# A change to a kernel

A Trainium2 kernel in raw Bass. Each change is traced through the code before it is run; then its result is given, and at the end why.

## The inputs

From the reference program:

~~~python
kernel_name = 'mk_macaron_d2_jaxref_r8_13ceb9'
~~~

The reference program's inputs, by name, type and shape:

~~~text
L0_attn_x: float32 [8, 256, 128]
L0_attn_w_qkv: float32 [384, 128]
L0_attn_b_qkv: float32 [384]
L0_attn_w_lepe: float32 [128, 1, 3]
L0_attn_b_lepe: float32 [128]
L0_ffn_router_w: float32 [64, 128]
L0_ffn_w_gate: float32 [64, 128, 96]
L0_ffn_w_up: float32 [64, 128, 96]
L0_ffn_w_down: float32 [64, 96, 128]
L0_ffn_ws_gate_up: float32 [128, 192]
L0_ffn_ws_down: float32 [96, 128]
L1_attn_Wq: float32 [128, 1024]
L1_attn_bq: float32 [1024]
L1_attn_Wk: float32 [128, 1024]
L1_attn_Wv: float32 [128, 1024]
L1_attn_Wproj: float32 [1024, 128]
L1_attn_bproj: float32 [128]
L1_attn_Wr: float32 [128, 160]
L1_attn_br: float32 [160]
L1_attn_b_nd: float32 [10, 128]
L1_ffn_Wg: float32 [128, 8]
L1_ffn_bg: float32 [8]
L1_ffn_W1: float32 [8, 128, 512]
L1_ffn_b1: float32 [8, 512]
L1_ffn_W2: float32 [8, 512, 128]
L1_ffn_b2: float32 [8, 128]
~~~

## The kernel

This version passes the check below. Parts that the changes do not touch are left out, as marked.

~~~python
from contextlib import ExitStack
import numpy as np
import concourse.bass as bass
from concourse import mybir
F32 = mybir.dt.float32
BF16 = mybir.dt.bfloat16
F16 = mybir.dt.float16
I32 = mybir.dt.int32
F32R = mybir.dt.float32r
ALU = mybir.AluOpType
ACT = mybir.ActivationFunctionType
AX = mybir.AxisListType
ds = bass.ds
P = 128
BATCH = 8
SEQ = 256
TOKENS = BATCH * SEQ
TILES = TOKENS // P
# ... lines 19 to 21 left out
E1, F1 = 8, 512
FC1 = F1 // P
H1, D1, NB1, SPAN = 16, 64, 10, 128
CH = H1 // 2
RH = 8
# ... lines 27 to 31 left out
    def on(self, ins):
        self.n += 1
        ins.then_inc(self.sem, 1)
        return self.n
class Core:
# ... lines 37 to 44 stand in the diff
        s = self.sem_ctx.enter_context(self.nc.semaphore(name))
        self.stage_sems.append(s)
        return s
    def indirect(self, totals):
        own = [(self.indirect_sems[i], self.indirect_counts[i]) for i in range(len(totals))]
        for i, n in enumerate(totals):
            self.indirect_counts[i] += n
        return own
    def wait_input(self, eng, q):
        eng.wait_ge(self.input_loaded[q], 16)
class Front:
    K, ROW, REGION = 2, 132, TOKENS
    group = 4
    groups = TILES // group
    SPANS = (slice(0, group), slice(group, TILES))
    ABSENT, TAKEN = -3.0e38, 3.0e38
    NOWHERE = 1 << 20
    PASSES = 2 * TOKENS // P + E1 - 1
    TILES_OUT = E1 * TOKENS // P + E1 - 1
    def __init__(self, core, name, ctx, w, fills):
        nc = core.nc
        sb = lambda n, s, d=F32: ctx.enter_context(nc.sbuf_tensor(f"{name}_{n}", s, d))
        sem = lambda n: core.sem(f"{name}_{n}")
        K, group = self.K, self.group
        self.core, self.w, self.fills = core, w, fills
        self.slots_dram = fills.slots_dram
        self.rows = sb("rows", [P, self.groups, K, group, self.ROW])
        self.xnT = sb("xnT", [P, group * P])
# ... lines 73 to 83 left out
        self.top = sb("top", [P, group, 8])
        self.repl = sb("repl", [P, group, 2 * E1])
        self.most = sb("most", [P, TILES])
        self.sel = sb("sel", [P, TILES, E1], BF16)
        self.run = sb("run", [P, self.groups + 1, E1], BF16)
# ... lines 89 to 91 left out
        self.both = sb("both", [P, TILES])
        self.where = sb("where", [P, K, TILES])
        self.slot = sb("slot", [P, K, TILES], I32)
# ... lines 95 to 105 left out
        self.numbered = sem("numbered")
        self.sel_ready = sem("sel_ready")
        self.run_ready = sem("run_ready")
        self.ranked = sem("ranked")
        self.slots_ready = sem("slots_ready")
# ... lines 111 to 117 stand in the diff
    def tiles(self, g):
        return slice(self.group * g, self.group * g + self.group)
    def fill(self, pool):
        pool.memset(self.logit[:, :, E1:2 * E1], self.ABSENT).then_inc(self.absent_filled, 1)
        pool.iota(self.offset[:, :], [[self.REGION, E1]], base=0, channel_multiplier=0,
                  allow_small_or_imprecise_dtypes=True).then_inc(self.offset_filled, 1)
    def number(self, pool, g):
        K, G = self.K, self.group
        rows = self.rows[:, g, :, :, :]
        pool.iota(rows[:, :, :, P:P + 1].rearrange("p k t n -> p k (t n)").bitcast(I32), [[1, K], [K, G]],
                  base=K * G * g, channel_multiplier=K * TILES).then_inc(self.numbered, 1)
        pool.memset(rows[:, :, :, P + 1:self.ROW], 0.0).then_inc(self.numbered, 1)
    def scatter(self, pool, g):
        for k in range(self.K):
            for t in range(self.group):
                at = self.slot[:, k, self.group * g + t:self.group * g + t + 1]
# ... lines 134 to 140 stand in the diff
            last = pe.transpose(out[:, P * t:P * t + P], self.rows[:, g, 0, t, 0:P], self.core.ident[:, :])
        return last
    def logits(self, pe, g, out):
        pe.wait_ge(self.loaded, 32)
        pe.wait_ge(self.xnT_ready, g + 1)
        for t in range(self.group):
# ... lines 147 to 149 left out
    def rank(self, pe, g, out):
        G, core = self.group, self.core
        flat = self.sel[:, self.tiles(g), :].rearrange("p t e -> p (t e)")
        each = lambda ap: ap.unsqueeze(1).to_broadcast([ap.shape[0], G, E1])
        pe.wait_ge(self.sel_ready, g + 1)
        pe.matmul(out[:, 0:G * E1], core.tri[:, :], flat, start=True, stop=False, skip_group_check=True)
        for d in range(1, G):
            pe.matmul(out[:, E1 * d:G * E1], core.ones[:, :], flat[:, 0:E1 * (G - d)], start=False, stop=False,
                      skip_group_check=True)
        if g:
            pe.wait_ge(self.run_ready, g)
            pe.matmul(out[:, 0:G * E1], core.ones[:, :], each(self.run[:, g, :]), start=False, stop=False,
                      skip_group_check=True)
        pe.wait_ge(self.offset_filled, 1)
        return pe.matmul(out[:, 0:G * E1], core.ones[0:1, :], each(self.offset[:, :]), start=False, stop=True,
                         skip_group_check=True)
    def route(self, dve, step, g, ps):
        K, G, tiles = self.K, self.group, self.tiles(g)
# ... lines 168 to 170 left out
        step(dve.tensor_tensor(self.logit[:, tiles, 0:E1], ps[:, 0:G * E1].rearrange("p (t e) -> p t e", e=E1),
                               self.bg[:, :].unsqueeze(1).to_broadcast([P, G, E1]), ALU.add))
# ... lines 173 to 176 left out
        step(dve.memset(self.top[:, :, K:8], self.ABSENT))
# ... lines 178 to 180 left out
        step(dve.tensor_scalar(self.sel[:, tiles, :], self.repl[:, :, 0:E1], 1.0e38, None, ALU.is_gt))
        dve.sem_inc(self.sel_ready, 1)
    def count(self, dve, step, g):
        if g:
            step(dve.tensor_reduce(self.new[:, :], self.sel[:, self.tiles(g), :].rearrange("p t e -> p e t"), AX.X,
                                   ALU.add))
            step(dve.tensor_tensor(self.run[:, g + 1, :], self.run[:, g, :], self.new[:, :], ALU.add))
        else:
            step(dve.tensor_reduce(self.new[:, :], self.sel[:, self.tiles(g), :].rearrange("p t e -> p e t"), AX.X,
                                   ALU.add))
            step(dve.tensor_copy(self.run[:, 1, :], self.new[:, :]))
        dve.sem_inc(self.run_ready, 1)
# ... lines 193 to 200 left out
    def deviation(self, act, h):
        if not h:
            act.activation(self.unused[:, 0:1], self.core.ones[:, 0:1], ACT.Sqrt)
        half = self.SPANS[h]
        act.wait_ge(self.var_ready, h + 1)
        act.activation(self.std[:, half], self.ve[:, half], ACT.Sqrt).then_inc(self.std_ready, 1)
    def statistics(self, dve, step, h):
        half = self.SPANS[h]
# ... lines 209 to 214 left out
        dve.tensor_scalar(self.ve[:, half], self.mean_var[:, half, 1], EPS, None, ALU.add).then_inc(self.var_ready, 1)
    def root(self, dve, step, h):
        half = self.SPANS[h]
# ... lines 218 to 236 left out
    def double(self, act, g):
        act.wait_ge(self.xn_ready, self.group * (g + 1))
        act.activation(self.rows[:, g, 1, :, 0:P], self.rows[:, g, 0, :, 0:P], ACT.Copy).then_inc(self.rows_doubled, 1)
class Early:
    GH = RH // 2
# ... lines 242 to 245 left out
        self.core = core
# ... lines 247 to 255 left out
        sb = lambda n, s, d=F32: ctx.enter_context(self.core.nc.sbuf_tensor(f"early_{n}", s, d))
# ... lines 257 to 266 left out
        sb = lambda n, s: ctx.enter_context(self.core.nc.sbuf_tensor(f"early_raw_{n}", s, F32))
# ... lines 268 to 277 left out
    def write_pads(self, sp):
        sp.wait_ge(self.pad_filled, 1)
        for s in range(2):
            for q in range(2):
                rows = self.z[s][q].ap().rearrange("(p h n) -> p h n", h=H1, n=ZW)
                for side in ((2 * SPAN,), (0, 2 * SPAN))[q]:
                    sp.dma_start(rows[:, :, side:side + SPAN],
                                 self.pad[:, :].unsqueeze(1).to_broadcast([P, H1, SPAN])).then_inc(self.pads_written, 16)
# ... lines 286 to 295 left out
    def sync(self, sp):
# ... lines 297 to 301 left out
        sp.dma_start(self.bp_row[:, :], w["bproj"].unsqueeze(0).to_broadcast([P, P])).then_inc(self.loaded, 16)
# ... lines 303 to 314 left out
    def rest(self, eng, i):
        raw, parts = self.cuts[i]
        if not i:
            eng.wait_ge(self.loaded, self.LOADS * 16)
            eng.tensor_scalar(self.bq[:, 1, :], self.bq[:, 0, :], -float(D1) ** -0.5, None, ALU.mult).then_inc(self.prepared, 1)
        eng.wait_ge(self.w_high, i + 1)
        rest_part(eng, parts[1], raw, parts[0]).then_inc(self.w_rest, 1)
class Ahead:
    def __init__(self, core):
        self.core = core
# ... lines 325 to 329 left out
        sb = lambda n, s, d=F32: ctx.enter_context(self.core.nc.sbuf_tensor(f"ahead_{n}", s, d))
# ... lines 331 to 347 left out
    def sync(self, sp):
        w = self.w
        sp.dma_start(self.bqkv[:, :, :], w["b_qkv"].unsqueeze(0).to_broadcast([P, 3, P])).then_inc(self.loaded, 16)
        sp.dma_start(self.wqkv[:, :, :], w["w_qkv"]).then_inc(self.loaded, 16)
        sp.dma_start(self.taps[:, :, :], w["w_lepe"].unsqueeze(0).to_broadcast([P, P, 3])).then_inc(self.loaded, 16)
        sp.dma_start(self.lepe_bias[:, :, :], w["b_lepe"].unsqueeze(0).to_broadcast([P, P, 1])).then_inc(self.loaded, 16)
        sp.dma_start(self.cos[:, :, :], w["rope_cos"]).then_inc(self.loaded, 16)
        sp.dma_start(self.sin[:, :, :], w["rope_sin"]).then_inc(self.loaded, 16)
    def step(self, pool, ins):
        pool.wait_ge(self.steps.sem, self.steps.on(ins))
    def constants(self, pool):
# ... lines 359 to 364 left out
        groups = self.head[:, :].rearrange("p (g j) -> p g j", j=HG)
# ... lines 366 to 392 left out
class Fills:
# ... lines 394 to 405 left out
    def sync(self, sp):
        sp.wait_ge(self.empty_filled, 2)
        source = self.empty[:, :, :].rearrange("p a n -> p (a n)").unsqueeze(1)
        for slots in self.slots:
            sp.dma_start(slots[1:1 + P * self.PER, :].rearrange("(p r a) n -> p r (a n)", p=P, a=self.ROWS),
                         source.to_broadcast([P, self.PER // self.ROWS, self.ROWS * Front.ROW])).then_inc(self.emptied, 16)
# ... lines 412 to 417 left out
def wait_sent(eng, sent, n):
    sem, before = sent
    eng.wait_ge(sem, before + n)
def bcast(ap, n):
    return ap.unsqueeze(len(ap.shape)).to_broadcast(list(ap.shape) + [n])
def constants(core):
    nc, ctx = core.nc, core.ctx
    core.x = ctx.enter_context(nc.sbuf_tensor("x", [P, TILES, P], F32))
    core.ident = ctx.enter_context(nc.sbuf_tensor("ident", [P, P], F32))
    core.identb = ctx.enter_context(nc.sbuf_tensor("identb", [P, P], BF16))
    core.tri = ctx.enter_context(nc.sbuf_tensor("tri", [P, P], BF16))
    core.before = ctx.enter_context(nc.sbuf_tensor("before", [P, P], BF16))
    core.ones = ctx.enter_context(nc.sbuf_tensor("ones", [P, P], BF16))
    core.psum = ctx.enter_context(nc.psum_tensor("psum", [P, 8, 512], F32))
    core.bank = [core.psum[:, i, :] for i in range(8)]
    core.const_filled = core.sem("const_filled")
    core.const_ready = core.sem("const_ready")
    def pool(eng):
# ... lines 436 to 439 left out
        eng.memset(core.ones[:, :], 1.0).then_inc(core.const_ready, 1)
# ... lines 441 to 449 left out
    def __init__(self, core, ctx, name, xn=None, padded=False):
        nc = core.nc
        self.core, self.padded = core, padded
        sb = lambda n, s, d=F32: ctx.enter_context(nc.sbuf_tensor(f"{name}_{n}", s, d))
# ... lines 454 to 475 left out
        def step(ins):
            dve.wait_ge(c.sem, c.on(ins))
# ... lines 478 to 523 left out
class QuarterNorm(LayerNorm):
    def __init__(self, core, ctx, name, banks, padded=False):
        super().__init__(core, ctx, name, padded=padded)
        nc = core.nc
        sb = lambda n: ctx.enter_context(nc.sbuf_tensor(f"{name}_{n}", [P, TILES], F32))
# ... lines 529 to 532 left out
    def step(self, dve, ins):
        dve.wait_ge(self.steps.sem, self.steps.on(ins))
# ... lines 535 to 538 left out
    def moments_of(self, dve, first, end):
        own = slice(first, end)
# ... lines 541 to 543 left out
        dve.tensor_scalar(self.ve[:, own], self.mean_var[:, own, 1], EPS, None, ALU.add).then_inc(self.var_ready, 1)
    def roots(self, dve, first, end, n):
        own = slice(first, end)
# ... lines 547 to 552 left out
    def guess(self, dve, first, end, n):
        own = slice(first, end)
        half, rstd = self.newton[:, own].bitcast(I32), self.rstd[:, own].bitcast(I32)
        dve.wait_ge(self.var_ready, n)
        self.step(dve, dve.tensor_scalar(half, self.ve[:, own].bitcast(I32), 1, None, ALU.logical_shift_right))
        self.step(dve, dve.tensor_scalar(rstd, half, -1.0, float(0x5F3759DF), ALU.mult, ALU.add))
    def refine(self, pool, step, first, end):
        own = slice(first, end)
        rstd, t, ve = self.rstd[:, own], self.newton[:, own], self.ve[:, own]
# ... lines 562 to 566 left out
    def shifts(self, dve, first, end):
        own = slice(first, end)
        dve.scalar_tensor_tensor(self.shift[:, own], self.mean_var[:, own, 0], -1.0, self.rstd[:, own], ALU.mult,
# ... lines 570 to 583 left out
    return pe.matmul(out, lhs[0], rhs[0], start=False, stop=stop)
def mixture_one(core, name, ctx, w):
    nc = core.nc
    sb = lambda n, s, d=F32: ctx.enter_context(nc.sbuf_tensor(f"{name}_{n}", s, d))
    bank = core.bank
# ... lines 589 to 599 stand in the diff
    FULL = TOKENS // SLOTS
    fill = sb("fill", [P, FULL])
    full = sb("full", [P, E1, FULL])
    cmp = sb("cmp", [P, E1, E1])
    tiles_of = sb("tiles_of", [P, E1])
    gap = sb("gap", [P, E1])
# ... lines 606 to 611 stand in the diff
    tile_sum = sb("tile_sum", [P, PASSES])
    tile_skip = sb("tile_skip", [P, PASSES])
    tile_at = sb("tile_at", [1, PASSES], I32)
    tile_expert = sb("tile_expert", [1, PASSES], I32)
    ex = sb("ex", [P, TILES, E1])
# ... lines 617 to 619 left out
    weight = sb("weight", [P, K, TILES])
    OUT, B2, B1 = F1, 2 * F1, 2 * F1 + P
    ALL = B1 + FC1
    w_all = sb("w_all", [P, E1, ALL])
    wt = [sb(f"wt{i}", [P, ALL]) for i in range(WBUF)]
    xin = sb("xin", [P, PASSES, ROW])
    xT = sb("xT", [P, 2, SLOTS])
    hT = sb("hT", [P, 2, FC1, SLOTS])
# ... lines 628 to 634 stand in the diff
    chain = sem("chain")
    counted = sem("counted")
    at_ready = sem("at_ready")
# ... lines 638 to 646 stand in the diff
    weight_ready = sem("weight_ready")
    x_loaded = [sem(f"x_loaded{i}") for i in range(len(GROUPS))]
    x_turned = sem("x_turned")
    xT_ready = sem("xT_ready")
    h_done = sem("h_done")
# ... lines 652 to 656 left out
    early = core.early if name == "f1" else None
    def sync(sp):
# ... lines 659 to 663 left out
        sp.dma_start(w_all[:, :, B2:B1], w["b2"].unsqueeze(0).to_broadcast([P, E1, P])).then_inc(w_loaded, 16)
        sp.dma_start(w_all[:, :, B1:ALL], w["b1"]).then_inc(w_loaded, 16)
        if early:
            early.sync(sp)
        regions = fr.slots_dram[1:1 + Front.TILES_OUT * SLOTS, :].rearrange("(a p) n -> p a n", p=P)
        def number(i):
            return sp.value_load(tile_at[0:1, i:i + 1], min_val=0, max_val=Front.TILES_OUT - 1)
        def read(first, end, numbers):
            for g, (a, b) in enumerate(GROUPS):
# ... lines 673 to 686 stand in the diff
        for q in range(4):
            sp.dma_start(back[:, 4 * q:4 * q + 4, :, :], rows_back[:, 4 * q:4 * q + 4, :, :]).then_inc(back_loaded[q], 16)
        if name == "g1":
            for q in range(4):
                sp.wait_ge(x_final, q + 1)
                sp.dma_start(core.out_rows[:, 4 * q:4 * q + 4, :], core.x[:, 4 * q:4 * q + 4, :]).then_inc(core.stored, 16)
    def gpsimd(pool):
        if early:
            early.gpsimd(pool)
        fr.fill(pool)
        for g in range(fr.groups):
            fr.number(pool, g)
        pool.memset(lower[:, :, :], 1.0).then_inc(lower_filled, 1)
        pool.iota(fill[:, :], [[SLOTS, FULL]], base=0, channel_multiplier=0,
                  allow_small_or_imprecise_dtypes=True).then_inc(lower_ready, 1)
        pool.iota(tile_number[:, :], [[1, PASSES]], base=0, channel_multiplier=0,
                  allow_small_or_imprecise_dtypes=True).then_inc(lower_ready, 1)
        pool.memset(taken[:, E1:E1 + 1], 0.0).then_inc(lower_ready, 1)
        pool.wait_ge(lower_filled, 1)
        pool.affine_select(out=lower[:, :, :], in_=lower[:, :, :], compare_op=ALU.is_gt, fill=0.0,
                           base=0, pattern=[[1, E1], [-1, E1]], channel_multiplier=0).then_inc(lower_ready, 1)
        fr.fills.wait(pool)
        pool.wait_ge(fr.numbered, 2 * fr.groups)
        for g in range(fr.groups):
# ... lines 711 to 713 left out
        for i in range(PASSES):
            pool.wait_ge(y_ready, i + 1)
            pool.indirect_dma_start(back_dram[:, :],
                                    bass.IndirectOffsetOnAxis(ap=xin[:, i, P:P + 1].bitcast(I32), axis=0),
                                    y[i % YBUF][:, :], None, bounds_check=K * TOKENS - 1,
                                    oob_is_err=False).then_inc(y_sent[i % YBUF][0], 16)
    def tensor(pe):
        def turned(g):
            fr.turn(pe, g, bank[g]).then_inc(fr.turned, 1)
        def logits(g):
# ... lines 724 to 732 stand in the diff
        turned(1)
        logits(1)
        rank(1)
        count(0)
        turned(2)
        logits(2)
# ... lines 739 to 750 stand in the diff
            pe.wait_ge(x_loaded[g], 16 * (GROUPS[g][1] - GROUPS[g][0]))
            if i >= 2:
                pe.wait_ge(xT_ready, i - 1)
            else:
                pe.wait_ge(fr.slots_ready, 3 + i)
            pe.transpose(bank[6 + i % 2][:, 0:P], xin[:, i, 0:P], core.ident[:, :]).then_inc(x_turned, 1)
        def hidden(i):
# ... lines 758 to 761 left out
            for c in range(FC1):
                last = pe.matmul(bank[i % 2][:, P * c:P * c + P], wt[i % WBUF][:, P * c:P * c + P], xT[:, i % 2, :],
                                 start=True, stop=True)
            last.then_inc(h_done, 1)
        def down(i):
            if i >= 2:
                pe.wait_ge(y_ready, i - 1)
            for c in range(FC1):
                pe.wait_ge(relu_done, FC1 * i + c + 1)
                last = pe.matmul(bank[4 + i % 2][:, 0:P], hT[:, i % 2, c, :],
                                 wt[i % WBUF][:, OUT + P * c:OUT + P * c + P],
                                 start=(c == 0), stop=(c == FC1 - 1))
# ... lines 774 to 790 stand in the diff
            if g:
                act.wait_ge(fr.logits_done, g)
            act.activation(fr.xnT[:, :], bank[g], ACT.Copy).then_inc(fr.xnT_ready, 1)
        fr.deviation(act, 0)
# ... lines 795 to 803 left out
        if early:
            early.scalar(act)
        act.wait_ge(shifted, 1)
        act.activation(ex[:, :, :], ex[:, :, :], ACT.Exp).then_inc(exp_done, 1)
        for i in range(PASSES):
# ... lines 809 to 811 left out
            for c in range(FC1):
                act.activation(hT[:, i % 2, c, :], bank[i % 2][:, P * c:P * c + P], ACT.Relu,
                               bias=wt[i % WBUF][:, B1 + c:B1 + c + 1]).then_inc(relu_done, 1)
        act.wait_ge(weight_ready, 1)
        for q in (2, 3):
            act.wait_ge(back_loaded[q], 16)
            for k in range(K):
# ... lines 819 to 821 left out
    def vector(dve):
        c_ = Chain(chain)
        def step(ins):
            dve.wait_ge(c_.sem, c_.on(ins))
        def routes(g):
            dve.wait_ge(fr.logits_done, g + 1)
            fr.route(dve, step, g, bank[4 + g])
            fr.count(dve, step, g)
            dve.wait_ge(fr.ranked, g + 1)
            fr.places(dve, step, g, bank[4 + g])
        def ends(tiles):
            step(dve.tensor_tensor(cmp[:, :, :], lower[:, :, :], tiles.unsqueeze(1).to_broadcast([P, E1, E1]), ALU.mult))
            step(dve.tensor_reduce(first_tile[:, :], cmp[:, :, :], AX.X, ALU.add))
            step(dve.tensor_tensor(end_tile[:, :], first_tile[:, :], tiles, ALU.add))
        def places_in_list(first, n):
            own = slice(first, first + n)
            step(dve.tensor_tensor(tile_cmp[:, own, :], bcast(tile_number[:, 0:n], E1),
                                   end_tile[:, :].unsqueeze(1).to_broadcast([P, n, E1]), ALU.is_ge))
            dve.tensor_reduce(tile_sum[:, own], tile_cmp[:, own, :], AX.X, ALU.add)
            step(dve.tensor_tensor(tile_pick[:, own, :], tile_cmp[:, own, :],
                                   gap[:, :].unsqueeze(1).to_broadcast([P, n, E1]), ALU.mult))
            step(dve.tensor_reduce(tile_skip[:, own], tile_pick[:, own, :], AX.X, ALU.add))
        def whole_tiles():
            dve.wait_ge(counted, 1)
            dve.wait_ge(lower_ready, 4)
            step(dve.scalar_tensor_tensor(full[:, :, :], bcast(ps_count[0], FULL), float(1 - SLOTS),
                                          fill[:, :].unsqueeze(1).to_broadcast([P, E1, FULL]), ALU.add, ALU.is_gt))
            step(dve.tensor_reduce(tiles_of[:, :], full[:, :, :], AX.X, ALU.add))
            dve.tensor_scalar(gap[:, :], tiles_of[:, :], -1.0, float(FULL), ALU.mult, ALU.add)
            ends(tiles_of[:, :])
            places_in_list(0, FIRST)
            dve.tensor_copy(tile_expert[:, 0:FIRST], tile_sum[0:1, 0:FIRST]).then_inc(experts_ready, 1)
            dve.tensor_tensor(tile_at[:, 0:FIRST], tile_skip[0:1, 0:FIRST], tile_number[0:1, 0:FIRST],
# ... lines 855 to 875 stand in the diff
                dve.wait_ge(h_done, i - 1)
            dve.tensor_copy(xT[:, i % 2, :], bank[6 + i % 2][:, 0:SLOTS]).then_inc(xT_ready, 1)
        def y_out(i):
            dve.wait_ge(y_done, i + 1)
            if i >= YBUF:
                wait_sent(dve, y_sent[i % YBUF], 16 * (i // YBUF))
            dve.tensor_tensor(y[i % YBUF][:, :], bank[4 + i % 2][:, 0:P], wt[i % WBUF][:, B2:B1], ALU.add).then_inc(y_ready, 1)
        def expert_of(i):
            return dve.value_load(tile_expert[0:1, i:i + 1], min_val=0, max_val=E1 - 1)
        def take_weights(i, e):
            if i >= WBUF:
                dve.wait_ge(y_ready, i - WBUF + 1)
            dve.tensor_copy(wt[i % WBUF][:, :], w_all[:, ds(e, 1), :].rearrange("p a n -> p (a n)")).then_inc(copied, 1)
# ... lines 889 to 896 left out
        whole_tiles()
        dve.wait_ge(experts_ready, 1)
        dve.wait_ge(w_loaded, 16 * (2 * E1 + 2))
        for i in range(WBUF):
# ... lines 901 to 931 stand in the diff
        step(dve.tensor_reduce(den[:, :], ex[:, :, :], AX.X, ALU.add))
        step(dve.scalar_tensor_tensor(den[:, :], total[:, :], 1e-9, den[:, :], ALU.mult, ALU.add))
        step(dve.reciprocal(den[:, :], den[:, :]))
        step(dve.tensor_scalar(den[:, :], den[:, :], 0.5, None, ALU.mult))
        step(dve.tensor_tensor(ex[:, :, :], ex[:, :, :], bcast(den[:, :], E1), ALU.mult))
        for k in range(K):
            step(dve.tensor_tensor(part[:, :, :], fr.place[:, :, :], bcast(fr.where[:, k, :], E1), ALU.is_equal))
# ... lines 939 to 941 left out
        for q in range(2):
            dve.wait_ge(back_loaded[q], 16)
            for k in range(K):
# ... lines 945 to 949 left out
        for q in (2, 3):
            for k in range(K):
                dve.wait_ge(back_scaled, 4 * (K * (q - 2) + k + 1))
# ... lines 953 to 956 left out
def mixture_zero(core, name, ctx, w):
    nc = core.nc
    sb = lambda n, s, d=F32: ctx.enter_context(nc.sbuf_tensor(f"{name}_{n}", s, d))
    ln = LayerNorm(core, ctx, name)
    bank = core.bank
    PAIRS = E0 // 2
    WP = 4
# ... lines 964 to 968 left out
    HALF = CHUNKS // 2
# ... lines 970 to 977 left out
    number = sb("number", [P, 2, CAPACITY, WP], BF16)
# ... lines 979 to 996 left out
    count = sb("count", [1, 2], I32)
# ... lines 998 to 1004 left out
    PASS = 8
    PASSES = TILES // PASS
# ... lines 1007 to 1009 left out
    S16 = sb("S", [P, RING, BLOCK], F16)
    S = S16[:, :, :].bitcast(BF16)
# ... lines 1012 to 1042 left out
    counted = sem("counted")
# ... lines 1044 to 1088 left out
    def sync(sp):
# ... lines 1090 to 1092 left out
        sp.dma_start(number_loaded[:, :], w["slot_number"].unsqueeze(0).to_broadcast([P, CAPACITY])).then_inc(loaded, 16)
        for q in range(QUADS):
# ... lines 1095 to 1100 left out
            sp.dma_start(wd[s][:, :, :], w["down"][:, WE * q:WE * q + WE, :]).then_inc(w_loaded[s], 16)
    def gpsimd(pool):
# ... lines 1103 to 1109 left out
        pool.tensor_copy(wpart[:, :, :, 4], bcast(token[:, :], PAIRS)).then_inc(filled, 1)
# ... lines 1111 to 1126 left out
    def tensor(pe):
# ... lines 1128 to 1149 left out
        for h in range(2):
            first, end = 8 * h, 8 * h + 8
# ... lines 1152 to 1158 left out
        last.then_inc(counted, 1)
# ... lines 1160 to 1179 left out
        for half in range(2):
            if half:
                pe.sem_inc(s_used[half], RING)
# ... lines 1183 to 1189 left out
            with pe.Fori(0, n) as t:
                for k in range(HALF):
                    pe.wait_ge(s_made[half], t * HALF + (k + 1))
# ... lines 1193 to 1195 left out
                    first = (half * HALF + k) * WP
# ... lines 1197 to 1201 left out
                    last.then_inc(s_used[half], 1)
            close(bank[4]).then_inc(weighed, 1)
            for k in range(HALF):
                close(chunk_bank[half * HALF + k]).then_inc(gathered, 1)
# ... lines 1206 to 1226 left out
        def down(q):
            g = q // 2
            pe.wait_ge(hT_ready, q + 1)
            if q % 2 == 0:
                if g >= 2:
                    pe.wait_ge(ys_ready, g - 1)
                else:
                    pe.wait_ge(wslot_ready, 1)
            for j in range(2):
                for i in range(2):
                    at = P * (2 * (q % 2) + j)
                    last = pe.matmul(y_bank(g)[CAPACITY * i:CAPACITY * i + CAPACITY, at:at + P],
                                     hiddenT[:, q % 2, P * j + CAPACITY * i:P * j + CAPACITY * i + CAPACITY],
                                     wd[q % WSLOTS][:, 2 * j + i, :], start=True, stop=True)
            last.then_inc(y_done, 1)
# ... lines 1242 to 1286 left out
    def scalar(act):
# ... lines 1288 to 1337 left out
        with act.Fori(0, passes) as t:
            for i, (_, tiles) in enumerate(BACK):
# ... lines 1340 to 1343 left out
                own = slice(P * tiles.start, P * tiles.stop)
                g = tiles.start // 4
                copy(sums[:, own], sum_bank[g][:, own.start - BLOCK * g:own.stop - BLOCK * g]).then_inc(sums_ready, 1)
    def vector(dve):
        ln.vector(dve)
        c = Chain(chain)
        def step(ins):
            dve.wait_ge(c.sem, c.on(ins))
# ... lines 1352 to 1390 left out
        dve.tensor_tensor(over[:, :, :], top[:, :, :], bcast(most[:, :], TOP0), ALU.add).then_inc(over_ready, 1)
        cut_weights(0)
        dve.wait_ge(counted, 1)
# ... lines 1394 to 1421 left out
        def take_columns(half):
            dve.wait_ge(weighed, half + 1)
# ... lines 1424 to 1426 left out
        for half in range(2):
# ... lines 1428 to 1430 left out
            with dve.Fori(0, n) as t:
                for k in range(HALF):
                    dve.wait_ge(s_used[half], t * HALF + (k + 1))
                    make_chunk(t, half * HALF + k, S16[:, k, :]).then_inc(s_made[half], 1)
# ... lines 1435 to 1438 left out
        for i in range(2):
            own = slice(CAPACITY * i, CAPACITY * i + CAPACITY)
# ... lines 1441 to 1501 left out
HG = 4
VW = 32
def attention_zero(core, name, ctx, w):
    nc = core.nc
    sb = lambda n, s, d=F32: ctx.enter_context(nc.sbuf_tensor(f"{name}_{n}", s, d))
    sem = lambda n: core.sem(f"{name}_{n}")
    bank = core.bank
# ... lines 1509 to 1513 left out
    STEPS = H0 // 2
    GROUPS = H0 // HG
    LEAD = 3
# ... lines 1517 to 1563 left out
    FIRST, END = -STEPS - LEAD, BATCH * STEPS + 4
# ... lines 1565 to 1596 left out
    def rope(eng, b, step, heads):
        s, n = b % 2, heads.stop - heads.start
        split = lambda m: m[s][:, :, :].rearrange("p t (h d) -> p t h d", d=D0)[:, :, heads, :]
        src, turn, out = split(elu), split(rot), split(z)
# ... lines 1601 to 1607 left out
    def stacks(eng, b, step, heads):
        s, n = b % 2, heads.stop - heads.start
        q, k = (stack[s][:, a, :, heads, :] for a in range(2))
        full = [z[s][:, 2 * a:2 * a + 2, :].rearrange("p t (h d) -> p t h d", d=D0)[:, :, heads, :] for a in range(2)]
# ... lines 1612 to 1624 left out
        def step(ins):
            pool.wait_ge(c.sem, c.on(ins))
# ... lines 1627 to 1648 left out
    def tensor(pe):
# ... lines 1650 to 1665 left out
        def turn_stack(b, v):
# ... lines 1667 to 1674 left out
            for g in range(2):
                first = HG * (2 * (v // 2) + g)
# ... lines 1677 to 1782 left out
        some = core.tri[:, :].unsqueeze(1).to_broadcast([P, 4, P])
# ... lines 1784 to 1835 left out
    def scalar(act):
# ... lines 1837 to 1847 left out
        def take_stack(b, v):
# ... lines 1849 to 1852 left out
            first = 2 * (v // 2)
            copy(turned[b % NT][v % 2][:, first:first + 2, :].bitcast(F32R),
                 bank[i].rearrange("p (g n) -> p g n", n=SEQ)).then_inc(tk_ready, 1)
        def take_values(b):
            act.wait_ge(vc_done, b + 1)
            if b >= NT:
                act.wait_ge(pv_done, GROUPS * (b - NT + 1))
# ... lines 1860 to 1895 left out
    def vector(dve):
        c = Chain(chain)
        def step(ins):
            dve.wait_ge(c.sem, c.on(ins))
# ... lines 1900 to 1914 left out
        def split_maxima(b):
# ... lines 1916 to 1918 left out
            full = negmax[:, :, :].unsqueeze(2).to_broadcast([P, 2, 4, H0])
            dve.tensor_copy(mparts[:, :, :, 0:H0], full).then_inc(hi_ready, 1)
# ... lines 1921 to 1938 left out
        def finish(m):
# ... lines 1940 to 1946 left out
            dve.tensor_tensor(attn[:, :, :, :], o[:, :, :, 0:D0], bcast(rden[:, :, :], D0), ALU.mult).then_inc(o_read, 1)
# ... lines 1948 to 1996 left out
def attention_one(core, name, ctx, w):
    nc = core.nc
    sb = lambda n, s, d=F32: ctx.enter_context(nc.sbuf_tensor(f"{name}_{n}", s, d))
    ln = QuarterNorm(core, ctx, name, core.bank[0:4])
    bank = core.bank
    RSCALE = float(D1) ** -0.5
    GH, GROWS = Early.GH, Early.GROWS
# ... lines 2004 to 2007 left out
    early = core.early
    wq, wk, wv, wr, wp, bq, br, bp_row, bnd, z = (early.wq, early.wk, early.wv, early.wr, early.wp, early.bq, early.br,
                                                  early.bp_row, early.bnd, early.z)
    XS = 4
    xs = [sb(f"xs_{part}", [P, XS, SEQ]) for part in ("high", "rest")]
    RT = sb("RT", [P, 2, SEQ])
    G = sb("G", [P, 2, H1, SPAN])
# ... lines 2015 to 2022 left out
    SLOTS = 4
# ... lines 2024 to 2050 left out
    STEPS = ([("R", 0), ("QK", 0)], [("G", 0), ("G", 1), ("QK", 1)], [("G", 2), ("G", 3), ("QK", 2)],
             [("G", 4), ("G", 5), ("QK", 3)], [("G", 6), ("G", 7), ("QK", 4)],
             [("QK", 5), ("V", 0)], [("QK", 6), ("V", 1), ("V", 2)], [("QK", 7), ("V", 3)])
    FIRST = ([("R", 0)] + [("G", j) for j in range(4)] + [("QK", 0), ("QK", 1)] + [("G", j) for j in range(4, 8)]
             + [("QK", 2), ("V", 0), ("V", 1), ("V", 2), ("V", 3)] + [("QK", j) for j in range(3, 8)])
    QK_AHEAD = 10
    def pair_pieces(n):
        found = []
        for b in range(2, BATCH, 2):
            for j in range(CH):
                first = CH * b + 2 * j - QK_AHEAD
# ... lines 2062 to 2065 left out
    def in_step(n):
        b, u = n // CH, n % CH
        own = [(b + 1, k) for k in STEPS[u] if k[0] != "QK" or b == 0] if b + 1 < BATCH else []
# ... lines 2069 to 2076 left out
    def last_read(b):
        own = [k for k in pieces if k[0] == b and k[1][0] not in "GO"] + [k for k in pieces if k[0] == b - b % 2
# ... lines 2079 to 2093 left out
    def sync(sp):
        for b in range(BATCH):
            s = b % 2
            for c in range(2):
# ... lines 2098 to 2104 left out
                if b == 0 and c == 0:
                    core.early.wait_pads(sp)
# ... lines 2107 to 2112 left out
    def gpsimd(pool):
        pool.memset(RT[:, :, :], 0.0).then_inc(zeroed, 1)
        def split(b):
# ... lines 2116 to 2118 left out
            full, high, rest = ln.xnT[:, SEQ * b:SEQ * b + SEQ], xs[0][:, b % XS, :], xs[1][:, b % XS, :]
            high_part(pool.tensor_copy, high, full).then_inc(xs_high, 1)
            pool.wait_ge(xs_high, b + 1)
            rest_part(pool, rest, full, high).then_inc(xs_ready, 1)
        def add_bias(b):
            xb = core.x[:, 2 * b:2 * b + 2, :]
            pool.wait_ge(ln.xn_ready, 4 * (b // 2 + 1))
            pool.tensor_tensor(xb, xb, bp_row[:, :].unsqueeze(1).to_broadcast([P, 2, P]), ALU.add).then_inc(x_biased, 1)
        c = Chain(refined)
        def step(ins):
            pool.wait_ge(c.sem, c.on(ins))
# ... lines 2130 to 2137 left out
        pool.wait_ge(early.prepared, 1)
# ... lines 2139 to 2153 left out
    def tensor(pe):
        ln.turn_quarter(pe, 0)
        early.wait_split(pe)
        def piece(b, kind):
# ... lines 2158 to 2185 left out
            else:
                t, half = j // 2, j % 2
# ... lines 2188 to 2216 left out
        def turn(b, c):
            for i in range(2):
                n = b * H1 + 2 * c + i
                pe.wait_ge(pn_ready, n + 1)
                if n >= 2:
                    pe.wait_ge(pT_ready, n - 1)
                for j in range(3):
                    last = pe.transpose(bank[2 + i][:, P * j:P * j + P], pr[:, n % SLOTS, P * j:P * j + P],
                                        core.ident[:, :])
                last.then_inc(p_turned, 1)
# ... lines 2227 to 2275 left out
    def store_piece(eng, is_act, b, kind):
# ... lines 2277 to 2286 left out
        elif which == "G":
            c, q, half = j // 4, (j % 4) // 2, j % 2
            if b:
                eng.wait_ge(z_written[c], 32 * b)
            first = RH * c + GH * half
            last = copy(G[:, q, first:first + GH, :], out.rearrange("p (h n) -> p h n", n=SPAN))
        elif which == "QK":
            own = (slice(None), chunk(b, j), s, slice(None))
# ... lines 2295 to 2307 left out
        else:
            t, half = j // 2, j % 2
# ... lines 2310 to 2315 left out
    def scalar(act):
# ... lines 2317 to 2319 left out
        def probabilities(n):
            o = n % SLOTS
            act.wait_ge(l_ready, n + 1)
            if n >= SLOTS:
                act.wait_ge(p_turned, n - SLOTS + 1)
# ... lines 2325 to 2356 left out
    def vector(dve):
# ... lines 2358 to 2365 left out
        def logits(b, h):
# ... lines 2367 to 2369 left out
            if n >= SLOTS:
                dve.wait_ge(p_ready, n - SLOTS + 1)
# ... lines 2372 to 2378 left out
        def invert(b, h):
            n = b * H1 + h
            dve.wait_ge(p_ready, n + 1)
            if POOL_NORMALISES and n >= SLOTS:
                dve.wait_ge(pn_ready, n - SLOTS + 1)
            dve.reciprocal(rinv[:, n % SLOTS, :], sums[:, n % SLOTS, :]).then_inc(inv_ready, 1)
# ... lines 2385 to 2409 left out
        core = Core(nc, ctx)
        core.out_rows = out.rearrange("(t p) d -> p t d", p=P)
# ... lines 2412 to 2414 left out
        core.fills = {name: OneFill(fills, i) for i, name in enumerate(("f1", "g1"))}
        core.early = Early(core)
        core.ahead = Ahead(core)
# ... lines 2418 to 2488 left out
    step = np.exp(np.arange(0, D0, 2, dtype=np.float32) * np.float32(-np.log(10000.0) / D0))
# ... lines 2490 to 2525 left out
~~~

## The check

Each version is built for the chip and then run in the instruction-level simulator with its race detector on. The run must end, and the outputs must be finite and agree with the reference within bounds. A version can fail by a data race, a semaphore race, a deadlock, NaN or inf, wrong values, a read of memory that it has not written, or a refusal by the build. The simulator fills memory that was never written with NaN and refuses most reads of bytes that still belong to an earlier tile.

## Change 1, to the kernel above

~~~diff
--- before.py
+++ after.py
@@ -37,8 +37,8 @@
     def __init__(self, nc, ctx):
         self.nc, self.ctx, self.sem_ctx = nc, ctx, ctx
         self.stage_sems = []
-        self.indirect_sems = [ctx.enter_context(nc.semaphore(f"indirect{i}")) for i in range(12)]
-        self.indirect_counts = [0] * 12
+        self.indirect_sems = [ctx.enter_context(nc.semaphore(f"indirect{i}")) for i in range(14)]
+        self.indirect_counts = [0] * 14
         self.input_loaded = [ctx.enter_context(nc.semaphore(f"input_loaded{q}")) for q in range(4)]
         self.stored = ctx.enter_context(nc.semaphore("stored"))
     def sem(self, name):
@@ -111,7 +111,7 @@
         self.rows_doubled = sem("rows_doubled")
     def expect(self, sent):
         self.rows_sent = sent
-    HALF_SENT = 16 * K * TILES // 2
+    GROUP_SENT = 16 * K * group
     def load(self, sp):
         sp.dma_start(self.wg[:, :], self.w["Wg"]).then_inc(self.loaded, 16)
         sp.dma_start(self.bg[:, :], self.w["bg"].unsqueeze(0).to_broadcast([P, E1])).then_inc(self.loaded, 16)
@@ -134,7 +134,7 @@
                 pool.indirect_dma_start(self.slots_dram[:, :], bass.IndirectOffsetOnAxis(ap=at, axis=0),
                                         self.rows[:, g, k, t, :], None,
                                         bounds_check=E1 * self.REGION, oob_is_err=False).then_inc(
-                                            self.rows_sent[g // 2][0], 16)
+                                            self.rows_sent[g][0], 16)
     def turn(self, pe, g, out):
         pe.wait_ge(self.xn_ready, self.group * (g + 1))
         for t in range(self.group):
@@ -589,11 +589,15 @@
     K = Front.K
     SLOTS = P
     PASSES, ROW = Front.PASSES, Front.ROW
-    FIRST = -(-(K * TOKENS // 2 - E1 * (SLOTS - 1)) // SLOTS)
+    GROUPS_READ = (2, 3, Front.groups)
+    FIRST, SECOND = (-(-(K * TOKENS * g // Front.groups - E1 * (SLOTS - 1)) // SLOTS) for g in GROUPS_READ[0:2])
+    WAVES = ((0, FIRST), (FIRST, SECOND), (SECOND, PASSES))
+    PARTS_AT = (20, 23, 26, 29)
     YBUF = 10
     WBUF = 3
-    GROUPS = ((0, 1), (1, 2), (2, 4), (4, FIRST), (FIRST, FIRST + 1), (FIRST + 1, FIRST + 3), (FIRST + 3, FIRST + 6),
-              (FIRST + 6, FIRST + 12), (FIRST + 12, FIRST + 20), (FIRST + 20, PASSES))
+    GROUPS = ((0, 1), (1, 2), (2, 4), (4, FIRST), (FIRST, FIRST + 1), (FIRST + 1, FIRST + 3), (FIRST + 3, SECOND),
+              (SECOND, SECOND + 1), (SECOND + 1, SECOND + 3), (SECOND + 3, SECOND + 6), (SECOND + 6, SECOND + 13),
+              (SECOND + 13, PASSES))
     EARLY, WARM = 14, 8
     fr = Front(core, name, ctx, w, core.fills[name])
     lower = sb("lower", [P, E1, E1])
@@ -606,6 +610,7 @@
     first_tile = sb("first_tile", [P, E1])
     end_tile = sb("end_tile", [P, E1])
     taken = sb("taken", [P, E1 + 1])
+    own_taken = sb("own_taken", [P, E1])
     tile_number = sb("tile_number", [P, PASSES])
     tile_cmp = sb("tile_cmp", [P, PASSES, E1])
     tile_pick = sb("tile_pick", [P, PASSES, E1])
@@ -628,7 +633,7 @@
     y = [sb(f"y{i}", [P, P]) for i in range(YBUF)]
     back = sb("back", [P, TILES, K, P])
     back_dram = nc.dram_tensor(f"{name}_back_dram", [K * TOKENS, P], F32)
-    ps_count = [bank[0][:, 0:E1], bank[2][:, 0:E1]]
+    ps_count = [bank[0][:, 0:E1], bank[2][:, 0:E1], bank[3][:, 0:E1]]
     sem = lambda n: core.sem(f"{name}_{n}")
     lower_filled = sem("lower_filled")
     lower_ready = sem("lower_ready")
@@ -638,9 +643,9 @@
     experts_ready = sem("experts_ready")
     shifted = sem("shifted")
     exp_done = sem("exp_done")
-    first_sent, second_sent, *y_sent = core.indirect([Front.HALF_SENT] * 2 +
-                                                     [16 * len(range(s, PASSES, YBUF)) for s in range(YBUF)])
-    fr.expect([first_sent, second_sent])
+    all_sent = core.indirect([Front.GROUP_SENT] * fr.groups + [16 * len(range(s, PASSES, YBUF)) for s in range(YBUF)])
+    group_sent, y_sent = all_sent[:fr.groups], all_sent[fr.groups:]
+    fr.expect(group_sent)
     w_loaded = sem("w_loaded")
     copied = sem("copied")
     back_scaled = sem("back_scaled")
@@ -673,14 +678,12 @@
                 for i in range(max(a, first), min(b, end)):
                     at = numbers[i - first] if i - first < len(numbers) else number(i)
                     sp.dma_start(xin[:, i:i + 1, :], regions[:, ds(at, 1), :]).then_inc(x_loaded[g], 16)
-        sp.wait_ge(at_ready, 1)
-        numbers = [number(i) for i in range(FIRST)]
-        wait_sent(sp, first_sent, Front.HALF_SENT)
-        read(0, FIRST, numbers)
-        sp.wait_ge(at_ready, 2)
-        numbers = [number(i) for i in range(FIRST, FIRST + EARLY)]
-        wait_sent(sp, second_sent, Front.HALF_SENT)
-        read(FIRST, PASSES, numbers)
+        for v, (first, end) in enumerate(WAVES):
+            sp.wait_ge(at_ready, v + 1)
+            numbers = [number(i) for i in range(first, min(end, first + EARLY))]
+            for g in range(GROUPS_READ[v - 1] if v else 0, GROUPS_READ[v]):
+                wait_sent(sp, group_sent[g], Front.GROUP_SENT)
+            read(first, end, numbers)
         for s in range(YBUF):
             wait_sent(sp, y_sent[s], 16 * len(range(s, PASSES, YBUF)))
         rows_back = back_dram[:, :].rearrange("(p t k) d -> p t k d", p=P, k=K)
@@ -724,9 +727,9 @@
             fr.logits(pe, g, bank[4 + g]).then_inc(fr.logits_done, 1)
         def rank(g):
             fr.rank(pe, g, bank[4 + g]).then_inc(fr.ranked, 1)
-        def count(half):
-            pe.wait_ge(fr.run_ready, 2 * half + 2)
-            pe.matmul(ps_count[half], core.ones[:, :], fr.run[:, 2 * half + 2, :], start=True, stop=True).then_inc(counted, 1)
+        def count(v):
+            pe.wait_ge(fr.run_ready, GROUPS_READ[v])
+            pe.matmul(ps_count[v], core.ones[:, :], fr.run[:, GROUPS_READ[v], :], start=True, stop=True).then_inc(counted, 1)
         turned(0)
         logits(0)
         rank(0)
@@ -739,12 +742,13 @@
         turned(3)
         rank(2)
         logits(3)
+        count(1)
         rank(3)
-        count(1)
+        count(2)
         some = core.tri[:, :].unsqueeze(1).to_broadcast([P, 4, P])
         def warm():
             for _ in range(WARM):
-                pe.matmul(bank[3], core.ones[:, :], some, start=True, stop=True)
+                pe.matmul(bank[5], core.ones[:, :], some, start=True, stop=True)
         warm()
         def turn(i):
             g = next(g for g, (_, end) in enumerate(GROUPS) if i < end)
@@ -774,17 +778,12 @@
             last.then_inc(y_done, 1)
         turn(0)
         for i in range(PASSES):
-            last_of_wave = i + 1 in (FIRST, PASSES)
-            if not last_of_wave:
+            if i + 1 < PASSES:
                 turn(i + 1)
             hidden(i)
-            if i not in (0, FIRST):
+            if i:
                 down(i - 1)
-            if last_of_wave:
-                down(i)
-                if i + 1 < PASSES:
-                    warm()
-                    turn(i + 1)
+        down(PASSES - 1)
     def scalar(act):
         def take(g):
             act.wait_ge(fr.turned, g + 1)
@@ -855,21 +854,28 @@
                               ALU.add).then_inc(at_ready, 1)
             step(dve.tensor_scalar(first_tile[:, :], first_tile[:, :], -1.0, float(FIRST), ALU.mult, ALU.add))
             step(dve.scalar_tensor_tensor(taken[:, 0:E1], first_tile[:, :], 0.0, tiles_of[:, :], ALU.max, ALU.min))
-        def other_tiles():
-            n, own = PASSES - FIRST, slice(FIRST, PASSES)
-            dve.wait_ge(counted, 2)
-            step(dve.tensor_tensor(full[:, :, :], bcast(ps_count[1], FULL),
-                                   fill[:, :].unsqueeze(1).to_broadcast([P, E1, FULL]), ALU.is_gt))
+        def more_tiles(v):
+            dve.wait_ge(counted, v + 1)
+            short = float(1 - SLOTS if v + 1 < len(WAVES) else 0)
+            step(dve.scalar_tensor_tensor(full[:, :, :], bcast(ps_count[v], FULL), short,
+                                          fill[:, :].unsqueeze(1).to_broadcast([P, E1, FULL]), ALU.add, ALU.is_gt))
             step(dve.tensor_reduce(tiles_of[:, :], full[:, :, :], AX.X, ALU.add))
             step(dve.scalar_tensor_tensor(gap[:, :], tiles_of[:, :], -1.0, taken[:, 1:E1 + 1], ALU.mult, ALU.add))
             step(dve.tensor_scalar(gap[:, :], gap[:, :], float(FULL), None, ALU.add))
             step(dve.tensor_tensor(tiles_of[:, :], tiles_of[:, :], taken[:, 0:E1], ALU.subtract))
-            ends(tiles_of[:, :])
-            places_in_list(FIRST, n)
-            step(dve.tensor_scalar(tile_sum[:, own], tile_sum[:, own], float(E1 - 1), None, ALU.min))
+        def numbers(v):
+            first, end = WAVES[v]
+            own = slice(first, end)
+            if v + 1 == len(WAVES):
+                step(dve.tensor_scalar(tile_sum[:, own], tile_sum[:, own], float(E1 - 1), None, ALU.min))
             dve.tensor_copy(tile_expert[:, own], tile_sum[0:1, own]).then_inc(experts_ready, 1)
-            dve.scalar_tensor_tensor(tile_at[:, own], tile_skip[0:1, own], taken[0:1, 0:1], tile_number[0:1, 0:n],
+            dve.scalar_tensor_tensor(tile_at[:, own], tile_skip[0:1, own], taken[0:1, 0:1], tile_number[0:1, 0:end - first],
                                      ALU.add, ALU.add).then_inc(at_ready, 1)
+        def take_second():
+            dve.wait_ge(at_ready, 2)
+            step(dve.tensor_scalar(first_tile[:, :], first_tile[:, :], -1.0, float(SECOND - FIRST), ALU.mult, ALU.add))
+            step(dve.scalar_tensor_tensor(own_taken[:, :], first_tile[:, :], 0.0, tiles_of[:, :], ALU.max, ALU.min))
+            step(dve.tensor_tensor(taken[:, 0:E1], taken[:, 0:E1], own_taken[:, :], ALU.add))
         def xT_out(i):
             dve.wait_ge(x_turned, i + 1)
             if i >= 2:
@@ -901,31 +907,39 @@
             take_weights(i, expert_of(i))
         routes(2)
         routes(3)
-        other_tiles()
         dve.tensor_tensor(ex[:, :, :], fr.logit[:, :, 0:E1], bcast(fr.most[:, :], E1), ALU.subtract).then_inc(shifted, 1)
-        dve.wait_ge(experts_ready, 2)
-        if early:
-            early.rest(dve, 0)
-            early.rest(dve, 1)
+        more_tiles(1)
+        ends(tiles_of[:, :])
         ahead = expert_of(WBUF)
         xT_out(0)
         for i in range(PASSES):
-            last_of_wave = i + 1 in (FIRST, PASSES)
-            if not last_of_wave:
+            if i + 1 < PASSES:
                 xT_out(i + 1)
-            if i not in (0, FIRST):
+            if i:
                 y_out(i - 1)
             if i >= 1 and i - 1 + WBUF < PASSES:
                 take_weights(i - 1 + WBUF, ahead)
+                if i + WBUF == FIRST:
+                    dve.wait_ge(experts_ready, 2)
+                if i + WBUF == SECOND:
+                    dve.wait_ge(experts_ready, 3)
                 if i + WBUF < PASSES:
                     ahead = expert_of(i + WBUF)
-            if last_of_wave:
-                y_out(i)
-                if i + 1 < PASSES:
-                    if early:
-                        early.rest(dve, 2)
-                        early.rest(dve, 3)
-                    xT_out(i + 1)
+            if i == 0:
+                places_in_list(FIRST, SECOND - FIRST)
+                numbers(1)
+                take_second()
+            if i == 2:
+                more_tiles(2)
+            if i == 3:
+                ends(tiles_of[:, :])
+            if i == 4:
+                places_in_list(SECOND, PASSES - SECOND)
+            if i == 5:
+                numbers(2)
+            if early and i in PARTS_AT:
+                early.rest(dve, PARTS_AT.index(i))
+        y_out(PASSES - 1)
         dve.wait_ge(exp_done, 1)
         step(dve.tensor_reduce(total[:, :], ex[:, :, :], AX.X, ALU.add))
         step(dve.tensor_tensor(ex[:, :, :], ex[:, :, :], fr.sel[:, :, :], ALU.mult))
~~~

### Trace

1. The hunks in order.
- Core: indirect semaphores and counters 12 -> 14.
- Front: `HALF_SENT` becomes `GROUP_SENT = 16 * K * group`. The scatter increments `rows_sent[g]`.
- mixture_one: three WAVES, 12 read GROUPS, new `own_taken`, third `ps_count` on bank 3, a new split of `core.indirect`.
- sync: one loop over waves.
- tensor: `count(v)`, order count(1), rank(3), count(2); warm matmuls go to bank 5; the wave-end branch is removed.
- vector: `other_tiles` is split into `more_tiles` and `numbers`, with a new `take_second`, spread from just before the pass loop to pass 5. `early.rest` moves to passes 20, 23, 26, 29.

2. Constants. PASSES = 4096/128 + 7 = 39. FIRST = ceil((2048-1016)/128) = 9. SECOND = ceil((3072-1016)/128) = 17. The waves are 0..9, 9..17, 17..39. GROUPS become (0,1),(1,2),(2,4),(4,9),(9,10),(10,12),(12,17),(17,18),(18,20),(20,23),(23,30),(30,39). They are contiguous and none crosses a wave end. `x_loaded` has len(GROUPS) = 12 members. Group (4,9) gets 5 DMAs, and `turn` waits for 80, the full sum. Only full totals are waited for, as the Trainium skill (DMA: Bandwidth & Descriptors) demands.

3. Indirect semaphores. The totals list has 4 + 10 = 14 entries, equal to the pool of 14. Each group scatters K*4 = 8 DMAs of 16, so 128 = GROUP_SENT. The y slots 0..8 carry 4 sends and slot 9 carries 3; `wait_sent` adds the count of the earlier stage. The second mixture maps onto the same indices with those bases, so no early pass arises.

4. Which groups does SP wait for? v=0: g 0,1. v=1: g 2. v=2: g 3. Can wave 1 read a tile that group 3 still writes? Its tiles come from `ps_count[1]`, the ones-matmul of `run[:, 3, :]`, with count - 127 > 128j, hence only tiles filled by groups 0 to 2. Group 3 ranks lie past them, since rank adds `run[:, g, :]`. The addresses are disjoint.

5. Tile arithmetic. Wave 0 takes min(max(9-first,0), tiles). In wave 1, gap = 16 - T + taken[e+1], and T - taken goes through `ends`. For expert e the address is the sum of gaps below e plus taken[0] plus number, that is 16e + taken[e] + (number - first_new[e]). That is the next unread tile. At least 17 - 9 = 8 tiles remain, equal to the wave length. `take_second` adds min(max(8-first,0), remaining), leaving 17 taken. Wave 2 uses short = 0, giving ceilings, at most 39 tiles in all. Surplus entries address at most 128 + 17 - 32 + 21 = 134, and TILES_OUT - 1 = 134. In bounds, with the expert clamped to 7.

6. Does `take_second` overwrite something still in use? It changes `taken`, which the `tile_at` instruction of numbers(1) reads. `dve.wait_ge(at_ready, 2)` stands in front. `first_tile` and `tiles_of` survive from `ends` before the loop to pass 0; only xT_out(0), xT_out(1) and places_in_list lie between, and none writes them. more_tiles(2) comes at pass 2, after both uses. `own_taken` is written by a stepped instruction immediately before its read. `tile_sum` is reduced without a step, but two stepped later DVE instructions follow before it is read.

7. PSUM on the front side. count(1) writes bank 2, which held turned(2). ACT's copy out of it is covered because logits(2) waits for `xnT_ready` 3. count(2) writes bank 3, which held turned(3); logits(3) waited for `xnT_ready` 4. Would warm spoil the third count? It now targets bank 5. After that the pass loop writes banks 0,1 (hidden), 4,5 (down) and 6,7 (turn), so banks 2 and 3 keep their counts until more_tiles(1) and more_tiles(2) at pass 2.

8. Is bank 5 free when warm writes it? It held logits(1) and rank(1), read by DVE in routes(1). count(2) has waited for `run_ready` 4, which DVE increments after stepped work of routes(2) and routes(3). The body of `places` is left out; its PSUM reads are in routes(1), behind which the later steps stand. down(1) rewrites bank 5 from the same PE queue, where matmuls complete in order.

9. Front-end waits. count(1) needs `run_ready` 3, given by DVE in routes(2) after logits(2), before its wait for ranked 3. rank(3) needs `sel_ready` 4; DVE reaches it once rank(2) and logits(3) have been done, both earlier on PE. No cycle. `counted` rises to 1, 2, 3, matching v+1.

10. Pass loop, first trips. PE: turn(0), turn(1), hidden(0), turn(2), hidden(1), down(0). DVE: xT_out(0), xT_out(1), wave-1 numbers; then xT_out(2), y_out(0), take_weights(3). xT_out(2) needs `h_done` 1, and hidden(0) has its weights from before the loop. at_ready 2 depends only on passes 0 and 1, both wave 0. SP then reads wave 1.

11. Middle. turn(9) is issued in PE trip 8 and needs wave 1, published at DVE trip 0. numbers(2) at trip 5 needs xT_out(6) and y_out(4), all wave 0. turn(17) in trip 16 therefore has its at_ready 3 long before. Group 3's scatter precedes the y sends on pool, so that wait ends too. Expert reads: trip 6 reads entry 9 after `experts_ready` 2; trip 14 reads entry 17 after `experts_ready` 3.

12. Steady buffers without the old drain. turn(i) waits for `xT_ready` i-1; xT_out(i) for `h_done` i-1; down(i) for `y_ready` i-1; take_weights(i+2) at trip i waits for `y_ready` i, satisfied by y_out(i-1) immediately before. Each is two or three deep, the rule already used inside a wave. ACT's waits for hT and PE's for banks 0,1 are left out. End: hidden(38), down(37), down(38); DVE y_out(37), y_out(38). All 39 happen once.

13. Moved `early.rest`: trips 20, 23, 26, 29 map to parts 0..3, all four run, and part 0 still prepares `bq`. Printed users wait for `prepared`. Could ACT's `early.scalar` wait for part 0 or 1 before the relus? Its body is left out; only such an unseen wait would close a cycle, and no printed line shows it.

14. `shifted` now comes directly after routes(3). `logit` is stepped, and `most` belongs to the route work, with stepped selection and counting behind it. `ex` is not touched until exp. `act.wait_ge(shifted, 1)` is met earlier than before.

15. Legality. more_tiles uses scalar_tensor_tensor with one PSUM input and one SBUF input, the form whole_tiles uses; two PSUM inputs would be the forbidden case. SP keeps 9, 8 and 14 loaded numbers per wave, at most 14 as before. SBUF grows by 32 bytes per partition. Semaphores grow by two permanent and two per such mixture; the total against the limit cannot be formed from the printed lines.

16. Weighing. No printed line yields a fault. The riskiest new access is DVE's read of the third count in bank 3 at pass 2, closed by moving warm to bank 5 and by `dve.wait_ge(counted, v + 1)`. Next is the wave-1 DRAM read beside group 3's scatter, closed by full-tile counting and the wait for group 2. What remains is the semaphore total and the hidden `early.scalar`. The forecast is a pass.

Verdict before the run: it passes the check (chance of passing: 82 in 100).

### Result

The version passed the check. It also gave the right result on a Trainium2 chip.

## Why change 1 passed

A near version failed with a data race:

~~~text
PsumBankConflict: PSUM bank conflict (core 0): DVE READ(psum) and the earlier PE WRITE(psum) both use PSUM bank 2, partitions 0-31, and nothing orders them: the earlier instruction is PE instruction #2814 and engine DVE is only synchronized with PE instructions through #2813.
Prior Instruction I-6465 :  PE Matmult wait:S[f1_run_ready]>=4 out=[dt.float32@psum_set+1032:[[4096, 128], [1, 8]]] in=[dt.bfloat16@f1_run_set+32:[[40, 128], [1, 8]], dt.bfloat16@ones_set:[[128, 128], [1, 128]]] start_tensor_calc=True stop_tensor_calc=True tile_size=(128, 128) tile_position=(0, 0)  update:S[f1_counted]++1
[cut]
~~~

From that version to this one:

~~~diff
--- before.py
+++ after.py
@@ -634,5 +634,5 @@
     back = sb("back", [P, TILES, K, P])
     back_dram = nc.dram_tensor(f"{name}_back_dram", [K * TOKENS, P], F32)
-    ps_count = [bank[0][:, 0:E1], bank[2][:, 0:E1], bank[2][:, E1:2 * E1]]
+    ps_count = [bank[0][:, 0:E1], bank[2][:, 0:E1], bank[3][:, 0:E1]]
     sem = lambda n: core.sem(f"{name}_{n}")
     lower_filled = sem("lower_filled")
@@ -749,5 +749,5 @@
         def warm():
             for _ in range(WARM):
-                pe.matmul(bank[3], core.ones[:, :], some, start=True, stop=True)
+                pe.matmul(bank[5], core.ones[:, :], some, start=True, stop=True)
         warm()
         def turn(i):
~~~

The change could most easily have broken at DVE's read of `ps_count[1]` in `more_tiles(1)`. DVE has then waited only for `counted` 2 and, in `routes(3)`, for `ranked` 4. PE issues `count(2)` right after `rank(3)`, and its wait, `run_ready` 4, is met before DVE waits for `ranked` 4. So the third count's matmul may run during that read.

The near version put both counts in bank 2, in columns 0-7 and 8-15. Its message names the PE write: wait `S[f1_run_ready]>=4`, input offset 32 (`run[:, 4, :]`), output offset 1032 = 2*512 + 8, which is `count(2)`. DVE was synchronized only through #2813, likely the last matmul of `rank(3)`. The DVE read is not named; likely it is `more_tiles(1)`, since `more_tiles(2)` waits for `counted` 3.

The deciding rule is the Trainium skill's PSUM page, and the message agrees: two engines must be ordered per bank and quadrant, and disjoint columns do not help. `bank[3][:, 0:E1]` separates the two. `warm()` then has to leave bank 3, or it would overwrite the third count before pass 2 (not run). Bank 5 is free: `routes(1)` has finished with it, and `down(1)` comes later on PE. The near version on a chip: not run.

The trace in hindsight. The forecast was right. Step 7 decided it: it lists the banks, finds that the pass loop leaves 2 and 3 alone, and sees why `warm` moved. It never asks whether `count(2)` can run beside DVE's read of the second count, the pair behind the near version's race; separate banks close that.

Step 6 is false in "only xT_out(0), xT_out(1) and places_in_list lie between": `numbers(1)` and the load `expert_of(WBUF)` lie there too. `numbers(1)` writes only `tile_expert` and `tile_at`, so the conclusion stands.

Steps 8, 12, 13 and 14 lean on left-out lines. The pass settles the doubts about `early.scalar` and the semaphore total.

To carry over. When a change adds a PSUM result that PE may write while DVE still reads an earlier one, check that the two lie in different banks or that a wait orders them, since disjoint columns of one bank do not suffice; then check which other matmuls, warm-up ones included, use the new bank.
